# A change to a kernel

A Trainium2 kernel in raw Bass. Each change is traced through the code before it is run; then its result is given, and at the end why.

## The inputs

The reference program's inputs, by name, type and shape:

~~~text
L0_attn_x: float32 [16, 512, 128]
L0_attn_Wq: float32 [128, 128]
L0_attn_bq: float32 [128]
L0_attn_Wk: float32 [128, 128]
L0_attn_bk: float32 [128]
L0_attn_Wv: float32 [128, 128]
L0_attn_bv: float32 [128]
L0_attn_Wo: float32 [128, 128]
L0_attn_bo: float32 [128]
L0_attn_relative_k: float32 [255, 8]
L0_attn_relative_v: float32 [255, 8]
L0_ffn_router_w: float32 [128, 8]
L0_ffn_router_b: float32 [8]
L0_ffn_w1: float32 [8, 128, 256]
L0_ffn_b1: float32 [8, 256]
L0_ffn_w2: float32 [8, 256, 128]
L0_ffn_b2: float32 [8, 128]
L0_ffn_sw1: float32 [2, 128, 256]
L0_ffn_sb1: float32 [2, 256]
L0_ffn_sw2: float32 [2, 256, 128]
L0_ffn_sb2: float32 [2, 128]
~~~

## The kernel

This version passes the check below. Parts that the changes do not touch are left out, as marked.

~~~python
import math
from contextlib import ExitStack
import numpy as np
import concourse.bass as bass
from concourse import mybir
F32 = mybir.dt.float32
F16 = mybir.dt.float16
U32 = mybir.dt.uint32
U8 = mybir.dt.uint8
ALU = mybir.AluOpType
ACT = mybir.ActivationFunctionType
AX_X = mybir.AxisListType.X
P = 128
B, L, D = 16, 512, 128
H, DK = 16, 8
# ... lines 16 to 19 left out
SCALE = float(np.float32(1.0) / np.sqrt(DK).astype(np.float32))
PAIRS = B // 2
TOK = 2 * L
QT = 4
QUADS = 8
ROWS = QT * QUADS
STEPS = L // ROWS
RT = L // P
TILES = STEPS * QUADS
REL_K = 3 * QT * DK
WIN = L + ROWS - QT
RK_COLS = 2 * L - QT
RV_COLS = (L - ROWS) + L
NT = B * L // P
TPB = L // P
S_BANKS = 4
GROUPS = L // P
GROUP_STEPS = P // ROWS
# ... lines 38 to 48 stand in the diff
IDENT = 36
CONSTS = IDENT + P
def attention_ffn(nc, x, wq_t, wk_t, wv_t, wo_t, bq, bk, bv, bo, rk_win, rv_win, rk_last, rv_last, rw, rb, w1, w2, b2,
                  sw1, sw2, sb2, b1_cols, consts, rel_scratch, out):
    with ExitStack() as ctx:
        def sb(name, shape, dt=F32):
            return ctx.enter_context(nc.sbuf_tensor(name, shape, dt))
        def sem(name):
            return ctx.enter_context(nc.semaphore(name))
        ps = ctx.enter_context(nc.psum_tensor("ps", [P, 8, 512], F32))
        x_pair = sb("x_pair", [P, 8, D])
        x_batch = x_pair[:, 0:TPB, :]
        attn_t = sb("attn_t", [P, B * L])
        const = sb("const", [P, CONSTS])
        m4, iota8, ident = const[:, M4:M4 + 4], const[:, IOTA:IOTA + NE], const[:, IDENT:IDENT + P]
        mask16h = sb("mask16h", [P, H], F16)
        mask8h = sb("mask8h", [P, DK], F16)
        mask4h = sb("mask4h", [P, QT, DK], F16)
        identh = sb("identh", [P, P], F16)
        wq_s, wk_s, wv_s, wo_s = (sb(n, [P, D]) for n in ("wq_s", "wk_s", "wv_s", "wo_s"))
# ... lines 69 to 72 left out
        rk_split = sb("rk_split", [REL_K, RK_COLS], F16)
# ... lines 74 to 76 left out
        w2_s = sb("w2_s", [P, EXPERTS, 2, D])
        w1_h, w1_l = (sb(n, [P, EXPERTS, HID], F16) for n in ("w1_h", "w1_l"))
        w2_h, w2_l = (sb(n, [P, EXPERTS, 2, D], F16) for n in ("w2_h", "w2_l"))
        b1_s = sb("b1_s", [P, EXPERTS, 2])
        b2_s = sb("b2_s", [EXPERTS, D])
# ... lines 82 to 88 left out
        xn = sb("xn", [P, 8, D])
        xn_t = sb("xn_t", [P, TOK])
        q_hi, q_lo = (sb(n, [P, TOK], F16) for n in ("q_hi", "q_lo"))
        k_hi, k_lo = (sb(n, [P, 2, KEYS], F16) for n in ("k_hi", "k_lo"))
        q_twice = sb("q_twice", [P, 2, TOK], F16)
        k_both = sb("k_both", [P, 2, 2, KEYS], F16)
        v_s = sb("v_s", [P, 8, D])
        v_far = sb("v_far", [P, 2, RT - FAR, D])
# ... lines 97 to 106 stand in the diff
        inv_sum = sb("inv_sum", [P, QUADS])
        probs = sb("probs", [P, QUADS, L])
        rk3 = probs[0:REL_K, 0:2, :].rearrange("p a c -> p (a c)")[:, 0:RK_COLS]
        probs_t = sb("probs_t", [P, QUADS, RT, P])
        v_masked = sb("v_masked", [P, 2 * ROWS, 4])
        r_masked = sb("r_masked", [P, 8, QT, DK])
        rel_o = sb("rel_o", [P, 2, 32])
        rel_t = sb("rel_t", [32, STEPS, 2, P])
        rel_nat = v_s[:, 0:TPB, :].rearrange("p t (h d) -> p t h d", h=H)
        o_sum_t = xn_t[:, 0:L]
        h_t = q_nat[:].rearrange("p b l c -> p b (l c)")
# ... lines 118 to 126 left out
        comb_t = sb("comb_t", [EXPERTS, L])
        acc = sb("acc", [P, 2, TPB, D])
        split = q_split[:].rearrange("p b h a l d -> p (b h a l d)")[:, 0:4 * L].rearrange("p (a s c) -> p a s c", a=2, s=2)
        h_hi, h_lo = split[:, 0], split[:, 1]
        halves = probs_t[:].rearrange("p q r c -> p (q r c)").bitcast(F16).rearrange("p (a s k c) -> p a s k c", a=2, s=SLOTS, k=2)
        hid_h, hid_l = halves[:, 0], halves[:, 1]
        hid = probs[:, 0:4, :].rearrange("p (e k) c -> p e k c", e=2)
        loaded, ffn_loaded = sem("loaded"), sem("ffn_loaded")
        w_high, w_low = sem("w_high"), sem("w_low")
        setup_dve = sem("setup_dve")
        setup_pool = sem("setup_pool")
        x_landed, q_twice_landed, k_both_landed = sem("x_landed"), sem("q_twice_landed"), sem("k_both_landed")
        x_batch_landed = sem("x_batch_landed")
        var_ready, rstd_ready, xn_ready, xn_tr = sem("var_ready"), sem("rstd_ready"), sem("xn_ready"), sem("xn_tr")
        xn_t_ready, proj_done, hi_ready = sem("xn_t_ready"), sem("proj_done"), sem("hi_ready")
        dve_link, ln_link = sem("dve_link"), sem("ln_link")
        operands_ready, q_split_ready, q_rel_tr = sem("operands_ready"), sem("q_split_ready"), sem("q_rel_tr")
        q_rel_ready = sem("q_rel_ready")
        stat_ready, stat_rel_ready = sem("stat_ready"), sem("stat_rel_ready")
        rk_landed, rv_landed = sem("rk_landed"), sem("rv_landed")
        score_done, max_done, exp_done, inv_done = sem("score_done"), sem("max_done"), sem("exp_done"), sem("inv_done")
        norm_done, tr_done, evac_act, evac_dve = sem("norm_done"), sem("tr_done"), sem("evac_act"), sem("evac_dve")
        av_v_done, av_r_done, v_red, r_red = sem("av_v_done"), sem("av_r_done"), sem("v_red"), sem("r_red")
        step_link = sem("step_link")
        rel_tr, rel_t_ready, rel_stored = sem("rel_tr"), sem("rel_t_ready"), sem("rel_stored")
        rel_landed, rel_nat_tr, o_ready, wo_done = sem("rel_landed"), sem("rel_nat_tr"), sem("o_ready"), sem("wo_done")
        ffn_link, x1_var, x1_rstd = sem("ffn_link"), sem("x1_var"), sem("x1_rstd")
        hn_ready, hn_tr, h_ready = sem("hn_ready"), sem("hn_tr"), sem("h_ready")
        h_low, hid_high, hid_low = sem("h_low"), sem("hid_high"), sem("hid_low")
        gate_done, gap_ready, e_gap_ready, comb_ready = sem("gate_done"), sem("gap_ready"), sem("e_gap_ready"), sem("comb_ready")
        comb_tr, comb_t_ready, bias_done, bias_added = sem("comb_tr"), sem("comb_t_ready"), sem("bias_done"), sem("bias_added")
        up_done, gelu_done, down_done, y_used = sem("up_done"), sem("gelu_done"), sem("down_done"), sem("y_used")
        final_ready, stored = sem("final_ready"), sem("stored")
        LOADS = 15
        FFN_LOADS = 11
        SETUP_DVE = 10
        SETUP_POOL = 3
        counted = (bias_added, h_low, hid_high, ln_link, x_landed, q_twice_landed, k_both_landed, x_batch_landed, av_r_done, av_v_done, bias_done, comb_ready, comb_t_ready, comb_tr, dve_link,
                   e_gap_ready, evac_act, evac_dve, exp_done, ffn_link, final_ready, gap_ready, gate_done,
                   gelu_done, h_ready, hi_ready, hn_ready, hn_tr, inv_done, max_done, norm_done,
                   o_ready, operands_ready, proj_done, q_rel_ready, q_rel_tr, q_split_ready, r_red, rel_landed,
                   rel_nat_tr, rel_stored, rel_t_ready, rel_tr, rk_landed, rstd_ready, rv_landed, score_done,
                   stat_ready, stat_rel_ready, step_link, stored, tr_done, up_done, v_red, var_ready,
                   wo_done, x1_rstd, x1_var, xn_ready, xn_t_ready, xn_tr, y_used)
        counted_back = (down_done, hid_low)
        block = ctx.enter_context(nc.Block())
        def bank_h(bank, n):
            return ps[:, bank, :].bitcast(F16)[:, 0:n]
        @block.sync
        def _(sp):
# ... lines 177 to 189 left out
            for dst, src in ((wq_s, wq_t), (wk_s, wk_t), (wv_s, wv_t)):
# ... lines 191 to 205 left out
            def value_window(s, multiplied):
                at = sp.snap(sp.to_reg(ROWS * DK * 4 * s))
                blocks = rv_win.bitcast(U8)[:, bass.ds(at, RT * P * DK * 4)].rearrange("p (t c) -> p t c", t=RT)
                sp.wait_ge(av_r_done, START + multiplied)
                sp.dma_start(rv_step[:].bitcast(U8), blocks[:, :, 0:ROWS * DK * 4]).then_inc(rv_landed, 16)
            def double(pair):
                sp.wait_ge(hi_ready, START + pair * 4 + 2)
                for half in range(2):
                    for copy in range(2):
                        sp.dma_start(q_twice[64 * copy:64 * copy + 64, half, :], q_hi[64 * half:64 * half + 64, :]).then_inc(q_twice_landed, 16)
                sp.wait_ge(hi_ready, START + pair * 4 + 4)
                sp.wait_ge(operands_ready, START + pair * 6 + 4)
                for half in range(2):
                    for piece, keys in enumerate((k_hi, k_lo)):
                        sp.dma_start(k_both[64 * piece:64 * piece + 64, half, :, :], keys[64 * half:64 * half + 64, :, :]).then_inc(k_both_landed, 16)
            def pair_windows(pair, ahead):
# ... lines 222 to 226 left out
                sp.wait_ge(rel_t_ready, START + (pair + 1) * STEPS)
                sp.dma_start(rel_scratch[bass.ds(row, 32), :], rel_t[:].rearrange("p s a c -> p (s a c)")).then_inc(rel_stored, 16)
            def next_rows(pair):
                following = sp.snap(sp.to_reg(pair + 1))
                sp.wait_ge(xn_ready, START + pair * 8 + 8)
                sp.dma_start(x_pair[:], x_rows[bass.ds(following, 1), :, :, :].rearrange("n p t d -> (n p) t d")).then_inc(x_landed, 16)
# ... lines 233 to 237 left out
            sp.wait_ge(rel_stored, START + PAIRS * 16)
            rel_rows = rel_scratch.rearrange("(b h) (t p d) -> b t p h d", h=H, p=P, d=DK)
            batch_rows = x.rearrange("(n t p) d -> n p t d", t=TPB, p=P)
            def load_rel(b):
                sp.dma_start(x_batch, batch_rows[bass.ds(b, 1), :, :, :].rearrange("n p t d -> (n p) t d")).then_inc(x_batch_landed, 16)
                for t in range(TPB):
                    sp.dma_start(rel_nat[:, t, :, :], rel_rows[bass.ds(b, 1), t, :, :, :].rearrange("b p h d -> (b p) h d")).then_inc(rel_landed, 16)
            out_rows = out.rearrange("(b t p) d -> b p t d", t=TPB, p=P)
            def store(b, slot):
                b = sp.snap(sp.to_reg(b))
                sp.wait_ge(final_ready, START + b + 1)
                sp.dma_start(out_rows[bass.ds(b, 1), :, :, :].rearrange("b p t d -> (b p) t d"), acc[:, slot, :, :]).then_inc(stored, 16)
            def load_next(b):
                sp.wait_ge(rel_nat_tr, START + b)
# ... lines 252 to 255 left out
            with sp.Fori(0, B // 2 - 1) as i:
# ... lines 257 to 262 left out
        @block.gpsimd
        def _(pool):
            nc.gpsimd.memset(half_pow[:], -0.5).then_inc(setup_pool, 1)
            nc.gpsimd.memset(e_const[:], math.e).then_inc(setup_pool, 1)
# ... lines 267 to 278 stand in the diff
                                        ALU.mult).then_inc(norm_done, 1)
            def deviations(pair):
                pool.wait_ge(var_ready, START + pair + 1)
# ... lines 282 to 296 stand in the diff
            with pool.Fori(0, PAIRS - 1) as pair:
                pair_steps(pair, True)
            pair_steps(PAIRS - 1, False)
            def deviations_after(b):
# ... lines 301 to 310 left out
            def batch(b, slot, ahead):
                for e in range(EXPERTS):
                    low_rows(b, slot, e)
                    if ahead and e == 3:
                        deviations_after(b + 1)
                    if ahead and e == 7:
# ... lines 317 to 325 left out
        def _(act):
            act.wait_ge(loaded, 16 * LOADS)
            act.wait_ge(setup_dve, SETUP_DVE)
            def rows_t(pair):
                for half in range(2):
                    act.wait_ge(xn_tr, START + pair * 2 + half + 1)
                    nc.scalar.activation(xn_t[:, half * L:(half + 1) * L], ps[:, half, :], ACT.Copy).then_inc(xn_t_ready, 1)
            def high_queries(pair):
                for b in range(2):
                    act.wait_ge(proj_done, START + pair * 8 + b + 1)
                    nc.scalar.activation(q_hi[:, b * L:(b + 1) * L], ps[:, 2 + b, :], ACT.Identity,
                                         bias=bq_col[:, 0:1]).then_inc(hi_ready, 1)
            def high_keys(pair):
                for b in range(2):
                    act.wait_ge(proj_done, START + pair * 8 + 2 + b + 1)
                    nc.scalar.activation(k_hi[:, b, 0:L], ps[:, b, :], ACT.Identity, bias=bks_col[:, 0:1])
                    nc.scalar.activation(k_hi[:, b, L:KEYS], ps[:, b, FAR * P:L], ACT.Identity, bias=bk_far_col[:, 0:1]).then_inc(hi_ready, 1)
            def relative_queries(pair, b):
                for half in range(2):
                    n = b * 2 + half
# ... lines 346 to 354 stand in the diff
            def exponentials(pair, s, q, first):
                act.wait_ge(max_done, START + pair * TILES + s * QUADS + q + 1)
                if not first:
                    act.wait_ge(tr_done, START + pair * TILES + (s - 1) * QUADS + q + 1)
                nc.scalar.activation(probs[:, q, :], ps[:, q % S_BANKS, :], ACT.Exp, bias=neg_max[:, q:q + 1],
                                     accum_out=row_sum[:, q:q + 1]).then_inc(exp_done, 1)
            def rel_out(pair, s):
# ... lines 362 to 371 stand in the diff
                        exponentials(pair, s, q - 1, first)
                exponentials(pair, s, QUADS - 1, first)
            def last_step(pair, ahead):
                for q in range(QUADS):
                    if q in ACT_EVAC:
                        evacuate(pair, STEPS - 1, q)
                    if q == 5:
                        rel_out(pair, STEPS - 2)
                    if ahead:
# ... lines 381 to 386 left out
                if ahead:
                    for b in range(2):
                        relative_queries(pair + 1, b)
                else:
                    act.wait_ge(ffn_loaded, 16 * FFN_LOADS)
                    nc.scalar.activation(w1_h[:], w1_s[:], ACT.Copy, scale=W_SCALE).then_inc(w_high, 1)
# ... lines 393 to 411 stand in the diff
            for b in range(2):
                relative_queries(0, b)
            with act.Fori(0, PAIRS - 1) as pair:
                pair_steps(pair, True)
# ... lines 416 to 430 left out
            def batch(b, slot, ahead):
# ... lines 432 to 447 left out
        def _(dve):
            dve.wait_ge(loaded, 16 * LOADS)
            nc.vector.tensor_copy(mask16h[:], const[:, M16:M16 + H]).then_inc(setup_dve, 1)
            nc.vector.tensor_copy(mask8h[:], const[:, M8:M8 + DK]).then_inc(setup_dve, 1)
            nc.vector.tensor_copy(mask4h[:], m4.unsqueeze(2).broadcast_to([P, QT, DK])).then_inc(setup_dve, 1)
            nc.vector.tensor_copy(identh[:], ident).then_inc(setup_dve, 1)
            nc.vector.tensor_copy(rk_split[:], rk3).then_inc(setup_dve, 1)
# ... lines 455 to 459 left out
            nc.vector.tensor_tensor(rk_split[32:64, :], rk3[32:64, :], rk_split[32:64, :], ALU.subtract).then_inc(setup_dve, 1)
            dve.wait_ge(setup_dve, SETUP_DVE)
            dve.wait_ge(setup_pool, SETUP_POOL)
            class Links:
                def __init__(self, semaphore, before):
                    self.semaphore, self.before, self.n = semaphore, before, 0
# ... lines 466 to 468 left out
                def wait(self):
                    dve.wait_ge(self.semaphore, START + self.before + self.n)
# ... lines 471 to 486 left out
            def normalised(pair):
                dve.wait_ge(rstd_ready, START + pair + 1)
# ... lines 489 to 491 left out
            def low_queries(pair):
                for b in range(2):
                    dve.wait_ge(hi_ready, START + pair * 4 + b + 1)
                    cols = slice(b * L, (b + 1) * L)
                    nc.vector.scalar_tensor_tensor(q_lo[:, cols], ps[:, 2 + b, :], bq_col[:, 0:1], q_hi[:, cols], ALU.add,
                                                   ALU.subtract).then_inc(operands_ready, 1)
            def low_keys(pair):
                for b in range(2):
                    dve.wait_ge(hi_ready, START + pair * 4 + 2 + b + 1)
                    nc.vector.scalar_tensor_tensor(k_lo[:, b, 0:L], ps[:, b, :], bks_col[:, 0:1], k_hi[:, b, 0:L], ALU.add, ALU.subtract)
                    nc.vector.scalar_tensor_tensor(k_lo[:, b, L:KEYS], ps[:, b, FAR * P:L], bk_far_col[:, 0:1], k_hi[:, b, L:KEYS],
                                                   ALU.add, ALU.subtract).then_inc(operands_ready, 1)
            def split_queries(pair):
                link = Links(dve_link, pair * SPLIT_LINKS)
                for b in range(2):
                    dve.wait_ge(proj_done, START + pair * 8 + 5 + b)
                    link(nc.vector.tensor_tensor(q_nat[:, b, :, :], ps[:, 2 + b, :].rearrange("p (l c) -> p l c", l=QT),
                                                 bq_row[:].unsqueeze(1).broadcast_to([P, QT, D]), ALU.add))
                    link.wait()
                    natural = q_nat[:, b, :, :].rearrange("p l (h d) -> p h l d", d=DK)
                    link(nc.vector.tensor_copy(q_split[:, b, :, 0, :, :], natural))
                    link.wait()
                    nc.vector.tensor_copy(q_split[:, b, :, 1, :, :], q_split[:, b, :, 0, :, :]).then_inc(q_split_ready, 1)
                    nc.vector.tensor_tensor(q_split[:, b, :, 2, :, :], natural, q_split[:, b, :, 0, :, :],
                                            ALU.subtract).then_inc(q_split_ready, 1)
                assert link.n == SPLIT_LINKS
# ... lines 518 to 538 stand in the diff
            def evacuate(pair, s, q):
                dve.wait_ge(tr_done, START + pair * TILES + s * QUADS + q + 1)
                nc.vector.tensor_copy(probs_t[:, q, :, :].rearrange("p r c -> p (r c)"), ps[:, 4 + q % 2, :]).then_inc(evac_dve, 1)
            def reciprocal(pair, s, q, first):
                dve.wait_ge(exp_done, START + pair * TILES + s * QUADS + q + 1)
                if not first:
                    dve.wait_ge(norm_done, START + pair * TILES + (s - 1) * QUADS + q + 1)
                nc.vector.reciprocal(inv_sum[:, q:q + 1], row_sum[:, q:q + 1]).then_inc(inv_done, 1)
            STEP_LINKS = 2
            def reduce_products(pair, s):
                link = Links(step_link, (pair * STEPS + s) * STEP_LINKS)
                dve.wait_ge(av_v_done, START + pair * STEPS + s + 1)
                link(nc.vector.tensor_tensor(v_masked[:], ps[:, 6, 0:256].rearrange("p (c h) -> p c h", h=4),
                                             m4.unsqueeze(1).broadcast_to([P, 2 * ROWS, 4]), ALU.mult))
                link.wait()
                for b in range(2):
                    last = nc.vector.tensor_reduce(attn_t[:, bass.ds(pair * TOK + b * L + s * ROWS, ROWS)],
                                                   v_masked[:, b * ROWS:(b + 1) * ROWS, :], op=ALU.add, axis=AX_X)
                last.then_inc(v_red, 1)
                dve.wait_ge(av_r_done, START + pair * STEPS + s + 1)
                link(nc.vector.tensor_tensor(r_masked[:], ps[:, 7, 0:256].rearrange("p (g l h) -> p g l h", l=QT, h=DK),
                                             m4.unsqueeze(1).unsqueeze(3).broadcast_to([P, 8, QT, DK]), ALU.mult))
# ... lines 561 to 582 stand in the diff
                evacuate(pair, STEPS - 1, DVE_EVAC[0])
                if ahead:
                    low_queries(pair + 1)
                    low_keys(pair + 1)
                evacuate(pair, STEPS - 1, DVE_EVAC[1])
                if ahead:
                    split_queries(pair + 1)
                    first_queries(pair + 1)
                reduce_products(pair, STEPS - 1)
                if ahead:
                    values(pair + 1)
                else:
                    dve.wait_ge(ffn_loaded, 16 * FFN_LOADS)
                    nc.vector.tensor_scalar(b2_s[:], b2_s[:], W_SCALE, None, ALU.mult).then_inc(w_low, 1)
                    for n, (weights, high, low) in enumerate(((w1_s, w1_h, w1_l), (w2_s, w2_h, w2_l))):
# ... lines 598 to 608 stand in the diff
                last_step(pair, ahead)
            variances(0)
            normalised(0)
            low_queries(0)
# ... lines 613 to 616 left out
            with dve.Fori(0, PAIRS - 1) as pair:
# ... lines 618 to 620 left out
            def prepare_attention(b, link):
                dve.wait_ge(rel_nat_tr, START + b + 1)
                nc.vector.tensor_tensor(o_sum_t, ps[:, 0, :], attn_t[:, bass.ds(b * L, L)], ALU.add).then_inc(o_ready, 1)
            def prepare_residual(b, slot, link):
# ... lines 625 to 627 left out
                link(nc.vector.tensor_tensor(xn[:, 0:TPB, :], ps[:, 1, :].rearrange("p (t d) -> p t d", t=TPB), x_batch, ALU.add))
# ... lines 629 to 729 left out
        def _(pe):
            pe.wait_ge(loaded, 16 * LOADS)
            pe.wait_ge(setup_dve, SETUP_DVE)
            def rows_t(pair):
                for half in range(2):
                    pe.wait_ge(xn_ready, START + pair * 8 + half * 4 + 4)
# ... lines 736 to 738 left out
            def project(w, bank):
                for b in range(2):
                    nc.tensor.matmul(ps[:, bank + b, :], w[:], xn_t[:, b * L:(b + 1) * L], start=True, stop=True).then_inc(proj_done, 1)
# ... lines 742 to 746 left out
            def natural_queries(pair):
                pe.wait_ge(operands_ready, START + pair * 6 + 2)
                for b in range(2):
                    for l in range(QT):
                        rows = xn_t[:, b * L:(b + 1) * L].rearrange("p (q l) -> p l q", l=QT)[:, l, :]
                        last = nc.tensor.matmul(ps[:, 2 + b, l * D:(l + 1) * D], rows, wq_s[:], start=True, stop=True)
                    last.then_inc(proj_done, 1)
            def relative_queries(pair, b):
                if b == 0:
                    pe.wait_ge(operands_ready, START + pair * 6 + 4)
                pe.wait_ge(q_split_ready, START + pair * 4 + b * 2 + 2)
                for half in range(2):
                    for h in range(8):
                        pieces = q_split[:, b, half * 8 + h, :, :, :].rearrange("p a l d -> p (a l d)")
# ... lines 761 to 777 stand in the diff
                    pe.wait_ge(rk_landed, START + (pair * STEPS + s + 1) * 16)
                if not (first and q < S_BANKS):
                    pe.wait_ge(exp_done, START + pair * TILES + s * QUADS + q - S_BANKS + 1)
                def keys(b):
                    return b.rearrange("k (a c) -> k a c", c=FAR * P)[:, 0::2, :] if group == 0 else b[:, 0:L]
                def columns(b):
                    return b.rearrange("p (a c) -> p a c", c=FAR * P) if group == 0 else b
# ... lines 785 to 799 stand in the diff
                    if q - 2 in ACT_EVAC:
                        pe.wait_ge(evac_act, START + (pair * STEPS + s) * len(ACT_EVAC) + ACT_EVAC.index(q - 2) + 1)
                    else:
                        pe.wait_ge(evac_dve, START + (pair * STEPS + s) * len(DVE_EVAC) + DVE_EVAC.index(q - 2) + 1)
                for rt in range(RT):
                    last = nc.tensor.transpose(ps[:, 4 + q % 2, rt * P:(rt + 1) * P], probs[:, q, rt * P:(rt + 1) * P], ident)
                last.then_inc(tr_done, 1)
            def value_products(pair, s, group):
                pe.wait_ge(evac_act, START + (pair * STEPS + s + 1) * len(ACT_EVAC))
                pe.wait_ge(evac_dve, START + (pair * STEPS + s + 1) * len(DVE_EVAC))
                pe.wait_ge(v_red, START + pair * STEPS + s)
                pe.wait_ge(rel_t_ready, START + pair * STEPS + s)
                for b in range(2):
                    for rt in range(RT):
                        for g in range(4):
                            at = b * 64 + (g // 2) * 32
                            cols = probs_t[:, :, rt, at:at + 32].rearrange("p q (l h) -> p q l h", l=QT)[:, :, :, (g % 2) * 4:(g % 2) * 4 + 4]
                            values = v_s[:, b * 4 + rt, :] if rt < group + FAR else v_far[:, b, rt - FAR, :]
                            last = nc.tensor.matmul(ps[32 * g:32 * g + 32, 6, b * P:(b + 1) * P], values[:, 32 * g:32 * g + 32], cols,
                                                    start=rt == 0, stop=rt == RT - 1, skip_group_check=True)
                last.then_inc(av_v_done, 1)
            def relative_products(pair, s, group):
                pe.wait_ge(rv_landed, START + (pair * STEPS + s + 1) * 16)
                pe.wait_ge(r_red, START + pair * STEPS + s)
                near = min(RT, group + FAR)
                for half in range(2):
                    for rt in range(near):
                        for g in range(4):
                            q = half * 4 + g
                            last = nc.tensor.matmul(ps[32 * g:32 * g + 32, 7, half * P:(half + 1) * P], rv_step[:, RT - 1 - rt, q * 32:q * 32 + 32],
                                                    probs_t[:, q, rt, :], start=rt == 0, stop=rt == near - 1, skip_group_check=True)
                last.then_inc(av_r_done, 1)
            def rel_transposes(pair, s):
                pe.wait_ge(r_red, START + pair * STEPS + s + 1)
                pe.wait_ge(v_red, START + pair * STEPS + s + 1)
# ... lines 835 to 847 stand in the diff
            def last_step(pair, ahead):
                s = STEPS - 1
                for q in range(QUADS):
                    transposes(pair, s, q)
                    if q == 4:
                        rel_transposes(pair, s - 1)
                    if ahead:
                        if q == 1:
                            pe.wait_ge(exp_done, START + (pair + 1) * TILES)
                            rows_t(pair + 1)
                        if q == 3:
                            project_queries(pair + 1)
                        if q == 5:
                            project_keys(pair + 1)
# ... lines 862 to 894 stand in the diff
            pair_steps(PAIRS - 1, False)
            pe.wait_ge(rel_t_ready, START + PAIRS * STEPS)
            pe.wait_ge(ffn_loaded, 16 * FFN_LOADS)
            def prepare_attention(b):
# ... lines 899 to 901 left out
                last.then_inc(rel_nat_tr, 1)
            def prepare_output(b):
                pe.wait_ge(o_ready, START + b + 1)
                for t in range(TPB):
                    last = nc.tensor.matmul(ps[:, 1, t * D:(t + 1) * D], o_sum_t[:, t * P:(t + 1) * P], wo_s[:], start=True, stop=True)
                last.then_inc(wo_done, 1)
            def prepare_h(b):
                pe.wait_ge(hn_ready, START + b + 1)
                for t in range(TPB):
                    last = nc.tensor.transpose(ps[:, 0, t * P:(t + 1) * P], xn[:, t, :], ident)
# ... lines 912 to 984 left out
def relative_windows(table_k, table_v):
    n = 2 * MAX_LEN - 1
    def at(apart):
# ... lines 988 to 990 left out
    keys = table_k[at(cols - (L - QT) - rows)]
# ... lines 992 to 1034 left out
~~~

## The check

Each version is built for the chip and then run in the instruction-level simulator with its race detector on. The run must end, and the outputs must be finite and agree with the reference within bounds. A version can fail by a data race, a semaphore race, a deadlock, NaN or inf, wrong values, a read of memory that it has not written, or a refusal by the build. The simulator fills memory that was never written with NaN and refuses most reads of bytes that still belong to an earlier tile.

## Change 1, to the kernel above

~~~diff
--- before.py
+++ after.py
@@ -38,11 +38,13 @@
 FAR = 2
 FAR_COLS = (RT - FAR) * P
 KEYS = L + FAR_COLS
+NEAR_GROUP = RT - FAR
 START = 1
 W_SCALE = 64.0
 LOOK = 2
 SLOTS = 4
 LAG = 2
+QUERIES_AT = 1
 ACT_EVAC = (0, 1, 2, 4, 5, 6)
 DVE_EVAC = (3, 7)
 M4, M16, IOTA, M8 = 0, 4, 20, 28
@@ -97,10 +99,15 @@
         q_nat = sb("q_nat", [P, 2, QT, D])
         q_split = sb("q_split", [P, 2, H, 3, QT, DK], F16)
         q_rel = sb("q_rel", [REL_K, P, 4, DK], F16)
-        stat_hi = sb("stat_hi", [P, 2, 2, QUADS, ROWS], F16)
-        stat_lo = sb("stat_lo", [P, 2, QUADS, 2, ROWS], F16)
-        stat_rel = sb("stat_rel", [REL_K, QUADS, 4, QT, DK], F16)
-        rk_step = sb("rk_step", [REL_K, WIN], F16)
+        odd_stat = xn[:].rearrange("p t d -> p (t d)").bitcast(F16).rearrange("p (n c) -> p n c", n=2)
+        stat_hi = (sb("stat_hi", [P, 2, 2, QUADS, ROWS], F16),
+                   odd_stat[:, 0].rearrange("p (a b q c) -> p a b q c", a=2, b=2, q=QUADS))
+        stat_lo = (sb("stat_lo", [P, 2, QUADS, 2, ROWS], F16),
+                   odd_stat[:, 1].rearrange("p (b q a c) -> p b q a c", b=2, q=QUADS, a=2))
+        odd_rel = q_nat[0:REL_K].rearrange("p b l c -> p (b l c)").bitcast(F16)[:, 0:QUADS * P]
+        stat_rel = (sb("stat_rel", [REL_K, QUADS, 4, QT, DK], F16),
+                    odd_rel.rearrange("k (q g l h) -> k q g l h", q=QUADS, g=4, l=QT))
+        rk_step = sb("rk_step", [REL_K, 2, WIN], F16)
         rv_step = sb("rv_step", [P, RT, ROWS * DK])
         neg_max = sb("neg_max", [P, QUADS])
         row_sum = sb("row_sum", [P, QUADS])
@@ -267,12 +274,15 @@
             nc.gpsimd.memset(comb[:], 1.0 / NS / W_SCALE).then_inc(setup_pool, 1)
             pool.wait_ge(setup_pool, SETUP_POOL)
             pool.wait_ge(setup_dve, SETUP_DVE)
-            def relative_queries(s):
+            def spread(s, odd):
                 quads = q_rel[:, bass.ds(s * QUADS, QUADS), :, :].rearrange("k q g h -> k (q g) h")
                 nc.gpsimd.tensor_tensor(
-                    stat_rel[:].rearrange("k q g l h -> k (q g) l h"),
+                    stat_rel[odd][:].rearrange("k q g l h -> k (q g) l h"),
                     quads.unsqueeze(2).broadcast_to([REL_K, QUADS * 4, QT, DK]),
                     mask4h[0:REL_K].unsqueeze(1).broadcast_to([REL_K, QUADS * 4, QT, DK]), ALU.mult).then_inc(stat_rel_ready, 1)
+            def relative_queries(pair, s, odd):
+                pool.wait_ge(score_done, START + pair * TILES + (s - 1) * QUADS)
+                spread(s, odd)
             def normalise(done, q):
                 pool.wait_ge(inv_done, START + done + q + 1)
                 nc.gpsimd.tensor_tensor(probs[:, q, :], probs[:, q, :], inv_sum[:, q:q + 1].broadcast_to([P, L]),
@@ -282,15 +292,17 @@
                 nc.gpsimd.tensor_tensor(rstd[:], var_eps[:], half_pow[:], ALU.pow).then_inc(rstd_ready, 1)
             def pair_steps(pair, ahead):
                 pool.wait_ge(q_rel_ready, START + (pair + 1) * 4)
-                relative_queries(0)
-                with pool.Fori(0, STEPS - 1) as s:
+                spread(0, 0)
+                def step(s, odd, more=True):
+                    if more:
+                        relative_queries(pair, s + 1, 1 - odd)
                     for q in range(QUADS):
-                        if q == 6:
-                            pool.wait_ge(score_done, START + pair * TILES + (s + 1) * QUADS)
-                            relative_queries(s + 1)
                         normalise(pair * TILES + s * QUADS, q)
-                for q in range(QUADS):
-                    normalise(pair * TILES + (STEPS - 1) * QUADS, q)
+                with pool.Fori(0, STEPS // 2 - 1) as i:
+                    step(2 * i, 0)
+                    step(2 * i + 1, 1)
+                step(STEPS - 2, 0)
+                step(STEPS - 1, 1, more=False)
                 if ahead:
                     deviations(pair + 1)
             deviations(0)
@@ -346,9 +358,10 @@
                     act.wait_ge(q_rel_tr, START + pair * 4 + n + 1)
                     nc.scalar.activation(q_rel[:, :, n, :], bank_h(n, 8 * P)[0:REL_K, :].rearrange("k (h q) -> k q h", h=DK),
                                          ACT.Copy).then_inc(q_rel_ready, 1)
-            def key_window(pair, s):
-                act.wait_ge(score_done, START + pair * TILES + s * QUADS)
-                act.dma_start(rk_step[:], rk_split[:, bass.ds(L - ROWS - ROWS * s, WIN)]).then_inc(rk_landed, 16)
+            def key_window(pair, s, odd, first=False):
+                if not first:
+                    act.wait_ge(score_done, START + pair * TILES + (s - 1) * QUADS)
+                act.dma_start(rk_step[:, odd, :], rk_split[:, bass.ds(L - ROWS - ROWS * s, WIN)]).then_inc(rk_landed, 16)
             def evacuate(pair, s, q):
                 act.wait_ge(tr_done, START + pair * TILES + s * QUADS + q + 1)
                 nc.scalar.activation(probs_t[:, q, :, :].rearrange("p r c -> p (r c)"), ps[:, 4 + q % 2, :], ACT.Copy).then_inc(evac_act, 1)
@@ -362,10 +375,14 @@
                 act.wait_ge(rel_tr, START + pair * STEPS + s + 1)
                 nc.scalar.activation(rel_t[:, bass.ds(s, 1), :, :].rearrange("p s a c -> p (s a c)"), ps[0:32, 6, 256:512],
                                      ACT.Copy).then_inc(rel_t_ready, 1)
-            def step(pair, s, first=False, rel=True):
+            def step(pair, s, odd, first=False, rel=True, more=True):
+                if more:
+                    key_window(pair, s + 1, 1 - odd)
+                if not first and 0 in ACT_EVAC:
+                    evacuate(pair, s - 1, 0)
                 for q in range(QUADS):
-                    if not first and q in ACT_EVAC:
-                        evacuate(pair, s - 1, q)
+                    if not first and q + 1 in ACT_EVAC:
+                        evacuate(pair, s - 1, q + 1)
                     if rel and q == 5:
                         rel_out(pair, s - 2)
                     if q:
@@ -393,19 +410,18 @@
                     nc.scalar.activation(w2_h[:], w2_s[:], ACT.Copy, scale=W_SCALE).then_inc(w_high, 1)
                 rel_out(pair, STEPS - 1)
             def pair_steps(pair, ahead):
-                step(pair, 0, first=True, rel=False)
-                key_window(pair, 1)
+                step(pair, 0, 0, first=True, rel=False)
                 act.wait_ge(rel_stored, START + pair * 16)
-                step(pair, 1, rel=False)
-                key_window(pair, 2)
-                with act.Fori(2, STEPS - 1) as s:
-                    step(pair, s)
-                    key_window(pair, s + 1)
-                step(pair, STEPS - 1)
-                if ahead:
-                    key_window(pair + 1, 0)
+                step(pair, 1, 1, rel=False)
+                with act.Fori(1, STEPS // 2 - 1) as i:
+                    step(pair, 2 * i, 0)
+                    step(pair, 2 * i + 1, 1)
+                step(pair, STEPS - 2, 0)
+                if ahead:
+                    key_window(pair + 1, 0, 0)
+                step(pair, STEPS - 1, 1, more=False)
                 last_step(pair, ahead)
-            key_window(0, 0)
+            key_window(0, 0, 0, first=True)
             rows_t(0)
             high_queries(0)
             high_keys(0)
@@ -518,21 +534,22 @@
             def values(pair):
                 for b in range(2):
                     dve.wait_ge(proj_done, START + pair * 8 + 7 + b)
-                    nc.vector.tensor_tensor(v_s[:, b * 4:b * 4 + 4, :], ps[:, b, :].rearrange("p (t c) -> p t c", t=RT),
+                    nc.vector.tensor_tensor(v_s[:, b * 4:b * 4 + 4, :], ps[:, 4 + b, :].rearrange("p (t c) -> p t c", t=RT),
                                             bv_row[:].unsqueeze(1).broadcast_to([P, RT, D]), ALU.add)
-                    nc.vector.tensor_tensor(v_far[:, b, :, :], ps[:, b, FAR * P:L].rearrange("p (t c) -> p t c", t=RT - FAR),
+                    nc.vector.tensor_tensor(v_far[:, b, :, :], ps[:, 4 + b, FAR * P:L].rearrange("p (t c) -> p t c", t=RT - FAR),
                                             rv_last_row[:].unsqueeze(1).broadcast_to([P, RT - FAR, D]), ALU.add).then_inc(operands_ready, 1)
-            def queries(pair, s):
-                dve.wait_ge(score_done, START + pair * TILES + s * QUADS)
+            def queries(pair, s, odd, first=False):
+                if not first:
+                    dve.wait_ge(score_done, START + pair * TILES + (s - 1) * QUADS)
                 rows = q_twice[:].rearrange("p a (b c) -> p (a b) c", b=2)[:, :, bass.ds(s * ROWS, ROWS)]
-                nc.vector.tensor_tensor(stat_hi[:].rearrange("p a b q (l h) -> p (a b) (q l) h", h=DK),
+                nc.vector.tensor_tensor(stat_hi[odd][:].rearrange("p a b q (l h) -> p (a b) (q l) h", h=DK),
                                         rows.unsqueeze(3).broadcast_to([P, 4, ROWS, DK]),
                                         mask8h[:].unsqueeze(1).unsqueeze(1).broadcast_to([P, 4, ROWS, DK]), ALU.mult)
                 for b in range(2):
                     for half in range(2):
                         rows = q_lo[:, bass.ds(b * L + s * ROWS, ROWS)].rearrange("p (q l) -> p q l", l=QT)
                         last = nc.vector.tensor_tensor(
-                            stat_lo[:, b, :, half, :].rearrange("p q (l h) -> p q l h", l=QT),
+                            stat_lo[odd][:, b, :, half, :].rearrange("p q (l h) -> p q l h", l=QT),
                             rows.unsqueeze(3).broadcast_to([P, QUADS, QT, DK]),
                             mask16h[:, half * 8:half * 8 + 8].unsqueeze(1).unsqueeze(1).broadcast_to([P, QUADS, QT, DK]), ALU.mult)
                 last.then_inc(stat_ready, 1)
@@ -561,22 +578,22 @@
                 link.wait()
                 nc.vector.tensor_reduce(rel_o[:].rearrange("p a (g h) -> p (a g) h", h=DK), r_masked[:].rearrange("p g l h -> p g h l"),
                                         op=ALU.add, axis=AX_X).then_inc(r_red, 1)
-            def step(pair, s, first=False, more=True):
+            def step(pair, s, odd, first=False, more=True):
                 for q in range(QUADS):
-                    if not first and q in DVE_EVAC:
-                        evacuate(pair, s - 1, q)
+                    if not first and q + 1 in DVE_EVAC:
+                        evacuate(pair, s - 1, q + 1)
                     dve.wait_ge(score_done, START + pair * TILES + s * QUADS + q + 1)
                     nc.vector.tensor_reduce(neg_max[:, q:q + 1], ps[:, q % S_BANKS, :], op=ALU.max, axis=AX_X,
                                             negate=True).then_inc(max_done, 1)
                     if q >= LAG:
                         reciprocal(pair, s, q - LAG, first)
+                    if more and q == QUERIES_AT:
+                        queries(pair, s + 1, 1 - odd)
                 for q in range(QUADS - LAG, QUADS):
                     reciprocal(pair, s, q, first)
-                if more:
-                    queries(pair, s + 1)
             def first_queries(pair):
                 dve.wait_ge(q_twice_landed, START + (pair + 1) * 64)
-                queries(pair, 0)
+                queries(pair, 0, 0, first=True)
             def last_step(pair, ahead):
                 if ahead:
                     normalised(pair + 1)
@@ -598,11 +615,13 @@
                         dve.wait_ge(w_high, n + 1)
                         nc.vector.scalar_tensor_tensor(low[:], weights[:], W_SCALE, high[:], ALU.mult, ALU.subtract).then_inc(w_low, 1)
             def pair_steps(pair, ahead):
-                step(pair, 0, first=True)
-                with dve.Fori(1, STEPS - 1) as s:
-                    step(pair, s)
-                    reduce_products(pair, s - 1)
-                step(pair, STEPS - 1, more=False)
+                step(pair, 0, 0, first=True)
+                with dve.Fori(0, STEPS // 2 - 1) as i:
+                    step(pair, 2 * i + 1, 1)
+                    reduce_products(pair, 2 * i)
+                    step(pair, 2 * i + 2, 0)
+                    reduce_products(pair, 2 * i + 1)
+                step(pair, STEPS - 1, 1, more=False)
                 if ahead:
                     variances(pair + 1)
                 reduce_products(pair, STEPS - 2)
@@ -761,17 +780,15 @@
                         last = nc.tensor.transpose(bank_h(b * 2 + half, 8 * P)[0:REL_K, h * P:(h + 1) * P], pieces, identh[:])
                     last.then_inc(q_rel_tr, 1)
             def project_values(pair):
-                pe.wait_ge(q_rel_ready, START + pair * 4 + 2)
                 for b in range(2):
                     for t in range(RT):
-                        last = nc.tensor.matmul(ps[:, b, t * D:(t + 1) * D], xn_t[:, b * L + t * P:b * L + (t + 1) * P], wv_s[:],
+                        last = nc.tensor.matmul(ps[:, 4 + b, t * D:(t + 1) * D], xn_t[:, b * L + t * P:b * L + (t + 1) * P], wv_s[:],
                                                 start=True, stop=True)
                     last.then_inc(proj_done, 1)
             def operands(pair):
                 pe.wait_ge(q_rel_ready, START + pair * 4 + 4)
-                pe.wait_ge(operands_ready, START + pair * 6 + 6)
                 pe.wait_ge(k_both_landed, START + (pair + 1) * 64)
-            def scores(pair, s, q, group, first):
+            def scores(pair, s, q, odd, group, first):
                 if q == 0:
                     pe.wait_ge(stat_ready, START + pair * STEPS + s + 1)
                     pe.wait_ge(stat_rel_ready, START + pair * STEPS + s + 1)
@@ -785,15 +802,15 @@
                 for b in range(2):
                     for half in range(2):
                         at = b * 64 + half * 32
-                        nc.tensor.matmul(columns(ps[at:at + 32, q % S_BANKS, :]), stat_hi[:, half, b, q, :], keys(k_both[:, half, b, :]),
+                        nc.tensor.matmul(columns(ps[at:at + 32, q % S_BANKS, :]), stat_hi[odd][:, half, b, q, :], keys(k_both[:, half, b, :]),
                                          start=True, stop=False, skip_group_check=True)
                 for b in range(2):
-                    nc.tensor.matmul(columns(ps[b * 64:b * 64 + 64, q % S_BANKS, :]), stat_lo[:, b, q, :, :].rearrange("p a c -> p (a c)"),
+                    nc.tensor.matmul(columns(ps[b * 64:b * 64 + 64, q % S_BANKS, :]), stat_lo[odd][:, b, q, :, :].rearrange("p a c -> p (a c)"),
                                      keys(k_hi[:, b, :]), start=False, stop=False, skip_group_check=True)
                 near = FAR * P if group == 0 else L
                 window = (ROWS - QT) - QT * q
-                nc.tensor.matmul(ps[:, q % S_BANKS, 0:near], stat_rel[:, q, :, :, :].rearrange("k g l h -> k (g l h)"),
-                                 rk_step[:, window:window + near], start=False, stop=True, skip_group_check=True).then_inc(score_done, 1)
+                nc.tensor.matmul(ps[:, q % S_BANKS, 0:near], stat_rel[odd][:, q, :, :, :].rearrange("k g l h -> k (g l h)"),
+                                 rk_step[:, odd, window:window + near], start=False, stop=True, skip_group_check=True).then_inc(score_done, 1)
             def transposes(pair, s, q):
                 pe.wait_ge(norm_done, START + pair * TILES + s * QUADS + q + 1)
                 if q >= 2:
@@ -835,13 +852,15 @@
                 for half in range(2):
                     last = nc.tensor.transpose(ps[0:32, 6, 256 + half * P:256 + (half + 1) * P], rel_o[:, half, :], ident)
                 last.then_inc(rel_tr, 1)
-            def step(pair, s, group, before, first=False, rel=True):
+            def step(pair, s, odd, group, before, first=False, rel=True):
+                if not first:
+                    transposes(pair, s - 1, 0)
                 for q in range(QUADS):
-                    if not first:
-                        transposes(pair, s - 1, q)
+                    if not first and q + 1 < QUADS:
+                        transposes(pair, s - 1, q + 1)
                     if rel and q == 4:
                         rel_transposes(pair, s - 2)
-                    scores(pair, s, q, group, first)
+                    scores(pair, s, q, odd, group, first)
                 if not first:
                     value_products(pair, s - 1, before)
                     relative_products(pair, s - 1, before)
@@ -862,33 +881,32 @@
                 if ahead:
                     natural_queries(pair + 1)
                 value_products(pair, s, GROUPS - 1)
-                if ahead:
+                relative_products(pair, s, GROUPS - 1)
+                if ahead:
+                    project_values(pair + 1)
                     pe.wait_ge(q_split_ready, START + (pair + 1) * 4 + 4)
-                    relative_queries(pair + 1, 0)
-                relative_products(pair, s, GROUPS - 1)
-                if ahead:
-                    relative_queries(pair + 1, 1)
+                    for b in range(2):
+                        relative_queries(pair + 1, b)
                 rel_transposes(pair, s)
                 if ahead:
-                    project_values(pair + 1)
                     operands(pair + 1)
             def pair_steps(pair, ahead):
-                step(pair, 0, 0, 0, first=True, rel=False)
-                step(pair, 1, 0, 0, rel=False)
-                with pe.Fori(2, GROUP_STEPS) as s:
-                    step(pair, s, 0, 0)
-                for group in range(1, GROUPS):
-                    step(pair, group * GROUP_STEPS, group, group - 1)
-                    with pe.Fori(group * GROUP_STEPS + 1, (group + 1) * GROUP_STEPS) as s:
-                        step(pair, s, group, group)
+                step(pair, 0, 0, 0, 0, first=True, rel=False)
+                pe.wait_ge(operands_ready, START + pair * 6 + 6)
+                for s in range(1, NEAR_GROUP * GROUP_STEPS + 1):
+                    step(pair, s, s % 2, s // GROUP_STEPS, (s - 1) // GROUP_STEPS, rel=s > 1)
+                with pe.Fori(NEAR_GROUP * GROUP_STEPS // 2, STEPS // 2 - 1) as i:
+                    step(pair, 2 * i + 1, 1, GROUPS - 1, GROUPS - 1)
+                    step(pair, 2 * i + 2, 0, GROUPS - 1, GROUPS - 1)
+                step(pair, STEPS - 1, 1, GROUPS - 1, GROUPS - 1)
                 last_step(pair, ahead)
             rows_t(0)
             project_queries(0)
             project_keys(0)
             natural_queries(0)
+            project_values(0)
             for b in range(2):
                 relative_queries(0, b)
-            project_values(0)
             operands(0)
             with pe.Fori(0, PAIRS - 1) as pair:
                 pair_steps(pair, True)
~~~

### Trace

1. The hunks, in order.
 - Constants: `NEAR_GROUP` = 4 - 2 = 2, `QUERIES_AT` = 1.
 - Buffers: `stat_hi`, `stat_lo`, `stat_rel` become pairs. The odd halves are views of `xn` and `q_nat`, and `rk_step` becomes `[REL_K, 2, WIN]`.
 - Pool: `spread` writes `stat_rel[odd]` one step ahead, gated by `score_done`.
 - ACT: `key_window` fills `rk_step[:, odd, :]` one step ahead. Evacuations move one q earlier, and loops run in pairs of steps.
 - DVE: `values` reads banks 4 and 5, `queries` runs at q == 1 for the next step, and evacuations move earlier.
 - PE: `project_values` uses banks 4 and 5, and two waits are dropped or moved. Scores index by `odd`, transposes run one q earlier, and the tail of `last_step` is reordered.

2. View sizes. `xn` is 8*128 fp32, which is 2048 F16 per partition. The view has n=2 of 1024; `stat_hi` needs 2*2*8*32 = 1024 and `stat_lo` 2*8*2*32 = 1024. `q_nat` is 2*4*128 fp32 = 2048 F16, and `odd_rel` takes 8*128 = 1024 on 96 partitions. All fit at partition 0. Growth is only `WIN` = 512+32-4 = 540 F16, about 1 KiB.

3. Can odd statistics collide with the LayerNorm use of `xn`? Odd data of step 15 is last read by the step-15 scores. DVE calls `variances(pair+1)` and `normalised(pair+1)` after `step(pair, STEPS - 1, ...)`, whose last `score_done` wait covers q=7 of step 15. In the other direction, `queries(pair, 1, 1)` runs at q == 1 of step 0, after two `score_done` waits. PE issued the `xn` transposes before those scores, and the PSUM page says matmuls complete in program order. The `xn` overlay closes.

4. Can Pool overwrite `q_nat` too early? `spread(1, odd=1)` comes after `pool.wait_ge(q_rel_ready, START + (pair + 1) * 4)`. That count follows `q_rel_tr`, which follows `q_split_ready` of both b, and those increments sit on the last readers of `q_nat`. Next, `split_queries(pair+1)` writes `q_nat` in DVE's `last_step`, after all of the step-15 scores. Closed.

5. Reuse of the two halves. For step s+1 the gate is `score_done >= START + pair*TILES + s*QUADS`, so steps 0..s-1 are finished. The half 1-odd was last read in step s-1. At s=0 the count is pair*128, at s=7 56 more, at s=14 112 more. The same expression in `key_window` protects the bytes of `rk_step`. For `key_window(pair + 1, 0, 0)` it is (pair+1)*128 - 8, so step 14 has finished with half 0. Bytes are safe against earlier readers.

6. Banks 4 and 5 in `project_values`. In `last_step`, `value_products` has waited for all evacuations of step 15, so the banks are free. DVE's `values` reads them; step 0 issues no transposes, and step 1 follows `pe.wait_ge(operands_ready, START + pair * 6 + 6)`, which counts `values`. `relative_queries` writes banks 0 to 3 only after operands_ready +4 and q_split_ready. The value matmuls no longer touch banks 0 and 1, so the removed `q_rel_ready` wait guarded nothing that remains. Closed.

7. Is there a cycle? PE step s issues tr0, tr1, scores0, tr2, scores1, and so on. ACT issues evac0, evac1, then evac2, exp0, exp1, evac4, exp2. tr(q+1) needs evacuation q-1; scores4 needs exp0; exp0 needs max0 and tr0. DVE's evac3 precedes max2, while tr3 precedes scores2. At q=6 evac7 waits for tr7, which PE issues before scores6 and which needs evac5, done at ACT's q=4. `rel_out` at q=5 needs `rel_tr`, issued at PE q=4 after `reduce_products(s-2)`, which DVE finishes after step s-1. No cycle is found.

8. Loop coverage. PE: python s = 1..8, with group at s=8 being 2 and before 1. `Fori(4, 7)` gives 9..14, then 15. DVE: 0, then 1..14, then 15, with products 0..13 in the loop and 14 after. ACT: 0, 1, 2..13, 14, 15. Pool: 0..13, 14, 15. Groups 2 and 3 give the same slices, since near = min(4, group+2) = 4. Consistent.

9. The counting on `rk_landed`. ACT writes `act.dma_start(rk_step[:, odd, :], ...).then_inc(rk_landed, 16)`; PE waits `rk_landed >= START + (pair * STEPS + s + 1) * 16`. In the old code the window for s+1 waited for every score of step s, and those scores had waited for window s to land. At most one window was in flight.

10. Now can window s+1 be issued while window s is in flight? First trip: `key_window(0, 0, 0, first=True)` issues window 0, with target 17. `step(pair, 0, 0)` opens with `key_window(0, 1, 1)`, whose wait is score_done >= 1 + 0, already true at the start value. Nothing ACT waits for in between depends on window 0 landing. Its only shown consumer is PE's score wait, which `relative_queries` on ACT does not follow.

11. Middle trip, s=5 of pair 0: window 6 is issued after score_done >= 41, so the scores of steps 0 to 4 are finished. These had waited for windows 0 to 4. Window 5, issued at the head of step 4, is awaited only by the scores of step 5 (target 97). ACT's other waits in step 4 concern max, transposes of step 3 and `rel_tr`. So windows 5 and 6 may both be outstanding on one semaphore. At the end, window (pair+1, 0) is issued after step 14's scores while window 15 has only step 15's scores to wait for it.

12. Does the shared ACT queue order the completions? The DMA page in the Trainium skill says completion is not FIFO per issuing engine. It also says two DMAs in flight on one semaphore can let a wait pass on the later DMA's engine increments, so each in-flight slot wants its own. Thus 17 or 97 can be met by increments of the neighbouring window while the needed half is partly unlanded. The suspicion stands: a wait that different increments can meet, with a data race on `rk_step` behind it.

13. The other run-ahead semaphores, `stat_ready` and `stat_rel_ready`, are each raised by one compute engine in order, so they do not share this. `rv_landed` still passes through `av_r_done`; the shown code keeps it single-buffered.

14. Weighing: overlays, banks and loop counts close. The remaining fault is `rk_landed` with two windows in flight, present from the first step. The detector is expected to report it as a semaphore race. The chief doubt is whether it treats DMAs of one queue as ordered.

Verdict before the run: it fails with a semaphore race (chance of passing: 22 in 100).

### Result

The version failed with a semaphore race.

~~~text
SemaphoreRace: PE (I-4088) waits for semaphore $125 rk_landed >= 17, which can be met by Activation (I-888) (incremented it to 17) and also by Activation (I-921) (incremented it to 33): on hardware the wait may pass after either.
~~~

## Trying a fix

Steps 9 to 12 found this fault. PE's target 17 is START + 16, the landing of window 0; I-888 is likely `key_window(0, 0, 0, first=True)` and I-921, reaching 33, window 1. This repair orders each window's increments after its predecessor's. Waiting in `key_window` covers every call and both halves.

~~~diff
--- before.py
+++ after.py
@@ -362,4 +362,5 @@
                 if not first:
                     act.wait_ge(score_done, START + pair * TILES + (s - 1) * QUADS)
+                    act.wait_ge(rk_landed, START + (pair * STEPS + s) * 16)
                 act.dma_start(rk_step[:, odd, :], rk_split[:, bass.ds(L - ROWS - ROWS * s, WIN)]).then_inc(rk_landed, 16)
             def evacuate(pair, s, q):
~~~

Window 1 now waits for 17, window 15 for 241 and the next pair's window 0 for 257, so each increment PE does not count follows those it counts. The awaited DMA was issued earlier and needs no later ACT work, so no cycle arises. Both halves and the issue one step ahead remain, and no buffer or semaphore is added. The remaining risk is a second fault among the `xn` and `q_nat` overlays or reordered waits, hidden until now; the printed chains make it unlikely. Chance of passing: 84 in 100.

The patched version passed the check.

The pass bears out the forecast, though the patched version was not run on a chip. The patch cures the fault and keeps both halves and the early issue. It gives up having two windows in flight, and ACT's later work now waits for window s to land. "Covers every call" is false: the line stands under `if not first:`, so `key_window(0, 0, 0, first=True)` has no such wait, and needs none, being the first window.

## Why change 1 failed

The rule comes from the message and the DMA page of the Trainium skill: a wait for at least a count does not show that the DMAs it counts have landed while another DMA, which the count leaves out and which was issued before they were known to have landed, is in flight and can raise the same semaphore.

Before the change, window s+1 waited for all scores of step s, which had waited for window s, so only one was in flight.

A chip would be exposed too: the skill page reports stale partitions from two DMAs sharing a semaphore. This kernel on a chip: not run.

The trace in hindsight. The trace's forecast was right. Steps 9 to 12 decided it: the old one-in-flight gate, the trivially true wait before window 1, and targets 17 and 97, all of which recount correctly (97 = 1 + 6*16).

Step 13's closing on `rv_landed` partly rests on left-out lines, since the calls of `value_window` are not printed.

The result settles the doubt in step 14: the detector does not treat the increments of these two DMAs from ACT as ordered merely by their queue. The closings in steps 3 to 8 agree with the patched version, which passed with those overlays, banks and loops kept and only a wait on `rk_landed` added.

To carry over. When a single DMA buffer becomes two halves filled a step ahead, check whether the next fill can be issued before the previous one is known to have landed; if so, and both halves share one completion semaphore, a wait that counts only the earlier fill cannot tell which has arrived.
